# A change to a kernel

A Trainium2 kernel in raw Bass. Each change is traced through the code before it is run; then its result is given, and at the end why.

## The inputs

The reference program's inputs, by name, type and shape:

~~~text
x: float32 [64, 64, 512]
itok_B_0_7: int32 [64]
itok_B_0_6: int32 [64]
L0_cond_weights: float32 [8, 64, 64]
L0_ffn_w_gate_up: float32 [4096, 512]
L0_ffn_w_proj: float32 [512, 2048]
L1_cond_W: float32 [512, 512]
L1_cond_A: float32 [8, 16, 512]
L1_cond_Bm: float32 [8, 512, 16]
L1_cond_scalings: float32 [8]
L1_ffn_router_w: float32 [4096, 512]
L1_ffn_router_b: float32 [4096]
L1_ffn_expert_w: float32 [8, 512, 512]
L1_ffn_expert_b: float32 [8, 512]
~~~

## The kernel

This version passes the check below. Parts that the changes do not touch are left out, as marked.

~~~python
from contextlib import ExitStack
import concourse.bass as bass
from concourse import mybir
F32 = mybir.dt.float32
F32R = mybir.dt.float32r
BF16 = mybir.dt.bfloat16
I32 = mybir.dt.int32
U16 = mybir.dt.uint16
ALU = mybir.AluOpType
ACT = mybir.ActivationFunctionType
AX = mybir.AxisListType
P = 128
D = 512
DC = D // P
NB_SAMPLES = 64
C = 64
T = NB_SAMPLES * C
BLK = 512
SUB = BLK // P
NBLK = T // BLK
SPB = BLK // C
HID = 4 * D
HC = HID // P
GROUP = 64
E = 8
RANK = 16
NT = T // P
PT = 8
KT = 12
KD = 2
EPS = 1.1920928955078125e-07
SCALE_FLOOR = 1.0011717677116394e-08
UW = 2 * D
UNITS = [u for j in range(HC) for u in ([("up", j), ("down", j // 2)] if j % 2 == 0 else [("up", j)])]
NU = len(UNITS)
def units_of(j):
    return [k for k, u in enumerate(UNITS) if u == ("up", j) or (j % 2 == 0 and u == ("down", j // 2))]
FRONT_AT = {1: ("t0",), 2: ("t1",), 3: ("xa",), 5: ("h0",), 7: ("h1",)}
RING = 6
AHEAD = 2
GU_ORDER = []
FIRST = ["q0", "q1", "q2", "mix0@0", "mix1@0", "mix0@1", "mix1@1"]
for _j in range(HC):
    FIRST.append(f"gu{_j}@0")
    GU_ORDER.append((0, _j))
    if _j + 2 < HC:
        FIRST += [f"q{k}" for k in units_of(_j + 2)]
    if _j >= AHEAD:
        FIRST.append(f"gu{_j - AHEAD}@1")
        GU_ORDER.append((1, _j - AHEAD))
SECOND = ["ss"] + [f"gu{_j}" for _j in range(HC - AHEAD, HC)] + ["t0", "t1", "xa", "h0", "h1"]
GU_ORDER += [(1, _j) for _j in range(HC - AHEAD, HC)]
REST = ["mix0", "mix1", "ss"]
for _j in range(HC):
    REST.append(f"gu{_j}")
    REST += FRONT_AT.get(_j, ())
TAIL = ["ss", "t0", "t1", "xa", "h0", "h1"]
KEPT = list(range(HC - RING, HC - 1))
SECOND_ORDER = KEPT + list(range(HC - RING)) + [HC - 1]
def second_slot(p):
    if p == HC - 1:
        return (HC - 1) % RING
    return KEPT[p % len(KEPT)] % RING
def use(i, name):
    if isinstance(i, int):
        if i < 2 and f"{name}@{i}" in FIRST:
            n = FIRST.index(f"{name}@{i}")
        elif i == 0:
            n = FIRST.index(name)
        elif i == 1:
            n = len(FIRST) + SECOND.index(name)
        elif i == NBLK:
            n = len(FIRST) + len(SECOND) + (NBLK - 2) * len(REST) + TAIL.index(name)
        else:
            n = len(FIRST) + len(SECOND) + (i - 2) * len(REST) + REST.index(name)
        return n, n
    base = len(FIRST) + len(SECOND) - 2 * len(REST) + REST.index(name)
    return i * len(REST) + base, base
def gu_count(i, j):
    return GU_ORDER.index((i, j)) if isinstance(i, int) and i < 2 else i * HC + j
def first_block(i):
    return isinstance(i, int) and i == 0
assert len(REST) % 2 == 0 and len(FIRST) % 2 == 0 and len(SECOND) % 2 == 0
def build(nc, x, idx7, idx6, cond_w, w_ffn, WcT, AT, Bt, scal, rwT, rb, ewT, eb, out):
    h_dram = nc.dram_tensor("h_scratch", (NT, P, DC, 2, P), F32, kind="Internal").ap()
    lead_dram = nc.dram_tensor("lead_scratch", (NT, P, D), F32, kind="Internal").ap()
    code_dram = nc.dram_tensor("code_scratch", (NT, P, 2 * D), BF16, kind="Internal").ap()
    hid_dram = nc.dram_tensor("hid_scratch", (HC - RING, P, BLK), F32, kind="Internal").ap()
    x1_dram = nc.dram_tensor("x1_scratch", (T, D), F32, kind="Internal").ap()
    root = ExitStack()
    with root:
        def sb(name, shape, dt, ctx=root):
            return ctx.enter_context(nc.sbuf_tensor(name, shape, dt))
        def pb(name, shape, ctx=root, dt=F32):
            return ctx.enter_context(nc.psum_tensor(name, shape, dt))
        def sem(name):
            return root.enter_context(nc.semaphore(name))
# ... lines 98 to 102 left out
        py = ExitStack()
# ... lines 104 to 107 left out
        wc_lo = sb("wc_lo", [P, DC, D], F32R, pa)
        a_hi = sb("a_hi", [P, DC, P], F32R, pa)
        a_lo = sb("a_lo", [P, DC, P], F32R, pa)
        b_hi = sb("b_hi", [P, D], F32R, pa)
        b_lo = sb("b_lo", [P, D], F32R, pa)
# ... lines 113 to 116 left out
        hid1 = sb("hid1", [P, RING, BLK], F32, pa)
# ... lines 118 to 120 left out
        hid = sb("hid", [P, 2, BLK], F32, pa)
# ... lines 122 to 136 left out
        q_raw = sb("q_raw", [P, 3, UW], F32, pq)
# ... lines 138 to 160 left out
        HO = D // 2
# ... lines 162 to 174 left out
        L = sb("L", [P, 2, E, HO], F32, p2)
# ... lines 176 to 198 left out
        raw_small = sem("raw_small")
# ... lines 200 to 203 left out
        ident_ready = sem("ident_ready")
        w_hi_ready = sem("w_hi_ready")
        w_lo_ready = sem("w_lo_ready")
# ... lines 207 to 214 left out
        qraw_in = [sem(f"qraw_in{b}") for b in range(3)]
# ... lines 216 to 233 left out
        w_done = sem("w_done")
# ... lines 235 to 263 left out
        A_USES = len(FIRST) + len(SECOND) + (NBLK - 2) * len(REST) + len(TAIL)
        def l1_use(l, name):
            return use(l + 1, name)
        def act_halves(i, k):
            if isinstance(i, int) and i == 0:
                return k
            return 2 + (i - 1) * 6 + k
        def l1_halves(l, k):
            if isinstance(l, int) and l == NBLK - 1:
                return 2 + (NBLK - 1) * 6 + k
            return act_halves(l + 1, 2 + k)
        XB = x.rearrange("(i s p) t -> i p s t", s=SUB, p=P)
        X1B = x1_dram.rearrange("(i s p) t -> i p s t", s=SUB, p=P)
        HB = h_dram.rearrange("(i s) p c v k -> i c v p s k", s=SUB)
        HT = h_dram.rearrange("n p c v k -> n p (c v k)")
        OT = out.rearrange("(n p) d -> n p d", p=P)
        X1T = x1_dram.rearrange("(n p) d -> n p d", p=P)
        RWT = rwT.rearrange("(c p) (e o) -> e p c o", p=P, o=D)
        EWT = ewT.rearrange("(c p) (e o) -> e p c o", p=P, o=D)
        def one(ap, i):
            if isinstance(i, int):
                return ap[i]
            names = " ".join("abcdef"[:len(ap.shape) - 1])
            return ap[bass.ds(i, 1)].rearrange(f"z {names} -> (z a) {names[2:]}"
                                               .replace("(z a)", "(z a)"))
        @block.sync
        def _(sp):
            def gather_mix(i, w, done):
                for q in range(SPB):
                    v = sp.value_load(subject_i[0:1, bass.ds(i * SPB + q, 1)], min_val=0, max_val=E - 1)
                    r = (q % 2) * C
                    sp.dma_start(w[r:r + C, q // 2, r:r + C],
                                 cond_w[bass.ds(v * C, C), :]).then_inc(done, 16)
            def load_h(n, u):
                sp.dma_start(hb[:, u, :, :, :].bitcast(F32).rearrange("p c v k -> p (c v k)"), one(HT, n)).then_inc(hb_in[u], 16)
            def keep_hid(j):
                sp.wait_ge(drained, use(1, f"gu{j}")[0] + 1)
                sp.dma_start(hid_dram[j], hid1[:, j % RING, :]).then_inc(hid1_out[j % RING], 16)
            def fetch_hid(r):
                p = len(KEPT) + r
                sp.wait_ge(hid1_out[r % RING], 16 * (r // RING + 1))
                sp.wait_ge(lo_ready, HC + r + 1)
                sp.wait_ge(sq_ready, HC + r + 1)
                sp.dma_start(hid1[:, second_slot(p), :], hid_dram[r]).then_inc(hid1_in[second_slot(p)], 16)
            sp.dma_start(subject_i[:, :], idx7).then_inc(subject_in, 16)
            sp.dma_start(hid[:, 0, :].rearrange("p (c n) -> p c n", c=DC),
                         AT.rearrange("(c p) n -> p c n", p=P)).then_inc(raw_small, 16)
            sp.dma_start(hid[:, 1, :], Bt).then_inc(raw_small, 16)
            sp.wait_ge(dconst, 2)
            sp.wait_ge(subject_in, 16)
            gather_mix(0, mixw, mixw_in)
            sp.dma_start(x_res[:, :, :], one(XB, 1)).then_inc(xmix1_in, 16)
            gather_mix(1, mixw1, mixw1_in)
            sp.dma_start(idx_i[:, :], idx6).then_inc(small_in, 16)
            sp.dma_start(scal_sb[:, :], scal).then_inc(small_in, 16)
            for k in range(3, NU):
                sp.wait_ge(q_in, 2 * (k - 2))
                sp.dma_start(q_raw[:, k % 3, :], w_ffn[k]).then_inc(qraw_in[k % 3], 16)
                if k == 5:
                    sp.wait_ge(drained, use(1, "mix1")[0] + 1)
                    sp.dma_start(x_mix[:, :, :], WcT.rearrange("(c p) n -> p c n", p=P)).then_inc(raw_small, 16)
                    sp.dma_start(x_res[:, :, :], one(XB, 0)).then_inc(xres_in, 16)
                for j in range(HC - RING):
                    if k == units_of(j + RING)[0]:
                        keep_hid(j)
            for r in range(3):
                fetch_hid(r)
            sp.wait_ge(w_lo_ready, 3)
            sp.dma_start(x_mix[:, :, :], one(XB, 2)).then_inc(xmix_in, 16)
            gather_mix(2, mixw, mixw_in)
            for r in range(3, HC - RING):
                fetch_hid(r)
            with sp.Fori(3, NBLK) as i:
                mixed = sp.snap(use(i - 1, "mix1")[0] + 1)
                sp.wait_ge(drained, mixed)
                sp.dma_start(x_mix[:, :, :], one(XB, i)).then_inc(xmix_in, 16)
# ... lines 340 to 351 left out
            def spill(n, u):
                sp.dma_start(one(lead_dram, n), lead[:, u, :]).then_inc(spilled, 16)
                sp.dma_start(one(code_dram, n), slot_code[:, u, :, :].bitcast(BF16).rearrange("p a n -> p (a n)")).then_inc(spilled, 16)
            def load_choices(n, u):
                sp.dma_start(lead_in[:, u, :], one(lead_dram, n)).then_inc(spill_in[u], 16)
                sp.dma_start(code_in[:, u, :, :].rearrange("p a n -> p (a n)"), one(code_dram, n)).then_inc(spill_in[u], 16)
# ... lines 358 to 389 left out
            def ahead(n, u, wait):
                sp.wait_ge(bias_step, wait)
                sp.dma_start(xin[:, u, :], one(X1T, n + 2)).then_inc(x1_in[u], 16)
            def ahead_choices(n, u, wait):
                sp.wait_ge(summed, wait)
                load_choices(n + 3, 1 - u)
# ... lines 396 to 408 left out
        def _(pool):
            nc.gpsimd.iota(adapter_i[:, :], pattern=[[0, 1]], base=0, channel_multiplier=1).then_inc(consts, 1)
            nc.gpsimd.memset(ident[:, :], 0.0).then_inc(ident_ready, 1)
            pool.wait_ge(ident_ready, 1)
            nc.gpsimd.affine_select(out=ident[:, :], in_=ident[:, :], compare_op=ALU.not_equal, fill=1.0,
                                    base=0, pattern=[[-1, P]], channel_multiplier=1).then_inc(ident_ready, 1)
            nc.gpsimd.memset(minus_half[:, :], -0.5).then_inc(ident_ready, 1)
            pool.wait_ge(ident_ready, 3)
            def power(i):
                pool.wait_ge(drained, use(i + 1, "ss")[0] + 1)
                if not (isinstance(i, int) and i == 0):
                    pool.wait_ge(x1_ready, i * SUB)
                nc.gpsimd.tensor_tensor(inv[:, :], var[:, :], minus_half[:, :], ALU.pow).then_inc(inv_ready, 1)
            power(0)
            with pool.Fori(1, NBLK - 1) as i:
                power(i)
            power(NBLK - 1)
        @block.scalar
        def _(act):
            def small_weights():
                act.wait_ge(raw_small, 32)
                nc.scalar.activation(a_hi[:, :, :], hid[:, 0, :].rearrange("p (c n) -> p c n", c=DC), ACT.Copy).then_inc(w_hi_ready, 1)
                nc.scalar.activation(b_hi[:, :], hid[:, 1, :], ACT.Copy).then_inc(w_hi_ready, 1)
            def linear_weights():
                act.wait_ge(raw_small, 48)
                act.wait_ge(filled, use(1, f"gu{HC - 1}")[0] + 1)
                nc.scalar.activation(wc_hi[:, :, :], x_mix[:, :, :], ACT.Copy).then_inc(w_hi_ready, 1)
            def mix(i):
                y = y1_hi if isinstance(i, int) and i == 1 else y_hi
                for u in range(2):
                    n, s = use(i, f"mix{u}")
                    act.wait_ge(filled, n + 1)
                    nc.scalar.activation(y[:, 2 * u:2 * u + 2, :], slot[s % 2][:, :, :], ACT.Copy)\
                        .then_inc(act_half, 1)
            def quant_in(k):
                act.wait_ge(qraw_in[k % 3], 16 * (k // 3 + 1))
                if k >= 3:
                    act.wait_ge(q_done, k - 2)
                nc.scalar.activation(q_mag[:, k % 3, :], q_raw[:, k % 3, :], ACT.Abs).then_inc(q_in, 1)
                nc.scalar.activation(q_sign[:, k % 3, :], q_raw[:, k % 3, :], ACT.Sign).then_inc(q_in, 1)
            def quant_out(k):
                act.wait_ge(q_done, k + 1)
                what, j = UNITS[k]
                if what == "up":
                    nc.scalar.activation(wgu[:, :, 2 * j * P:(2 * j + 2) * P],
                                         q_res[:, k % 2, :].rearrange("p (c k) -> p c k", c=DC), ACT.Copy).then_inc(w_done, 1)
                else:
                    nc.scalar.activation(wpj[:, 2 * j:2 * j + 2, :],
                                         q_res[:, k % 2, :].rearrange("p (c k) -> p c k", c=2), ACT.Copy).then_inc(w_done, 1)
            def silu(i, j):
                n, s = use(i, f"gu{j}")
                act.wait_ge(filled, n + 1)
                if isinstance(i, int) and i < 2:
                    k = gu_count(i, j)
                    if k >= 2:
                        act.wait_ge(drained, use(GU_ORDER[k - 2][0], f"gu{GU_ORDER[k - 2][1]}")[0] + 1)
                else:
                    k = j
                    act.wait_ge(drained, (use(i, f"gu{j - 2}")[0] if j >= 2 else use(i, "mix0")[0]) + 1)
                nc.scalar.activation(gate[:, k % 2, :], slot[s % 2][:, 0, :], ACT.Silu).then_inc(gate_ready, 1)
            def high_and_square(i, j, h):
                if not (first_block(i) and j < 2):
                    act.wait_ge(proj_done, i * HC + (j - 1))
                nc.scalar.activation(hid_hi[:, j % 2, :], h, ACT.Copy).then_inc(hi_ready, 1)
                if not (first_block(i) and j == 0):
                    act.wait_ge(ss_ready, i * HC + j)
                nc.scalar.activation(sq[:, :], h, ACT.Square).then_inc(sq_ready, 1)
            def hidden(i, j):
                act.wait_ge(drained, use(i, f"gu{j}")[0] + 1)
                high_and_square(i, j, hid[:, j % 2, :])
            def second_hidden(p):
                j = SECOND_ORDER[p]
                if j in KEPT or j == HC - 1:
                    act.wait_ge(drained, use(1, f"gu{j}")[0] + 1)
                else:
                    act.wait_ge(hid1_in[second_slot(p)], 16 * (j // len(KEPT) + 1))
                high_and_square(1, p, hid1[:, second_slot(p), :])
            def turn(l, u):
                n, s = l1_use(l, f"t{u}")
                act.wait_ge(filled, n + 1)
                nc.scalar.activation(x1t_hi[:, 2 * u:2 * u + 2, :], slot[s % 2][:, :, :], ACT.Copy).then_inc(act_half, 1)
                if u == 1 and not (isinstance(l, int) and l == NBLK - 1):
                    act.wait_ge(x1_stored, (l + 1) * 16)
                    act.dma_start(x_res[:, :, :], one(XB, l + 1)).then_inc(xres_in, 16)
            def adapt(l):
                act.wait_ge(xa_masked, l + 1)
                nc.scalar.activation(xa_hi[:, :], xa[:, :], ACT.Copy).then_inc(xa_hi_ready, 1)
            def copy_h(l, u):
                n, s = l1_use(l, f"h{u}")
                act.wait_ge(filled, n + 1)
                if u == 1:
                    act.wait_ge(h_stored, l * 128 + 64)
                nc.scalar.activation(ht[:, :, 0, :], slot[s % 2][:, :, :], ACT.Copy).then_inc(act_half, 1)
            def send_h(l, u):
                n, s = l1_use(l, f"h{u}")
                act.wait_ge(drained, n + 1)
                for b in range(2):
                    for v in range(2):
                        dst = HB[l, 2 * u + b, v] if isinstance(l, int) else \
                            HB[bass.ds(l, 1), 2 * u + b, v].rearrange("z p s k -> (z p) s k")
                        act.dma_start(dst, ht[:, b, v, :].bitcast(F32).rearrange("p (s k) -> p s k", k=P))\
                            .then_inc(h_stored, 16)
            def store_h(l, u):
                copy_h(l, u)
                send_h(l, u)
            def store_x1(i):
                act.wait_ge(x1_ready, (i + 1) * SUB)
                act.dma_start(one(X1B, i), x_res[:, :, :]).then_inc(x1_stored, 16)
            for k in range(3):
                act.dma_start(q_raw[:, k % 3, :], w_ffn[k]).then_inc(qraw_in[k % 3], 16)
            act.dma_start(x_mix[:, :, :], one(XB, 0)).then_inc(xmix_in, 16)
            for k in range(3):
                quant_in(k)
            mix(0)
            quant_out(0)
            mix(1)
            small_weights()
            quant_in(3)
            for j in range(HC):
                if j == 0:
                    quant_out(1)
                silu(0, j)
                for k in units_of(j + 1):
                    quant_out(k)
                hidden(0, j)
                for k in units_of(j + 2):
                    if k + 1 < NU and k + 1 > 3:
                        quant_in(k + 1)
                if j >= AHEAD:
                    silu(1, j - AHEAD)
            second_hidden(0)
            for j in range(HC - AHEAD, HC):
                silu(1, j)
            linear_weights()
            store_x1(0)
            for p in range(1, HC):
                second_hidden(p)
                if p in (2, 3):
                    turn(0, p - 2)
                if p == 5:
                    adapt(0)
# ... lines 550 to 554 left out
            with act.Fori(2, NBLK) as i:
                mix(i)
                for j in range(HC):
                    silu(i, j)
# ... lines 559 to 570 left out
            def split_router(e):
                act.wait_ge(rraw_in[e], 16)
                nc.scalar.activation(rw_hi[:, e, :, :], rraw[:, e, :, :], ACT.Copy).then_inc(rhi, 1)
            act.wait_ge(proj_done, NBLK * HC)
            split_router(0)
# ... lines 576 to 591 left out
            def seed(s, b):
                nc.scalar.activation(plane[b][:, :, :], bias_sb[:, s, 2 * b:2 * b + 2, :], ACT.Copy).then_inc(seeded, 1)
            def evacuate(n, s, planes=range(4)):
                for b in planes:
                    act.wait_ge(plane_filled, n * PT + (4 * s + b + 1))
                    nc.scalar.activation(L[:, s, 2 * b:2 * b + 2, :], plane[b][:, :, :], ACT.Copy).then_inc(evac, 1)
                    if not (isinstance(n, int) and n == NT - 1 and s == 1):
                        act.wait_ge(evac, n * PT + (4 * s + b + 1))
                        seed(1 - s, b)
            def stand(n, s):
                act.wait_ge(tour, n * (2 * KT) + (s + 1) * KT)
                if not isinstance(n, int) or n * 2 + s > 1:
                    act.wait_ge(code_done, n * 2 + (s - 1))
                flat = L[:, s, :, :].rearrange("p e n -> p (e n)")
                nc.scalar.activation(sgn[:, s, :], flat, ACT.Sign).then_inc(signs, 1)
                act.wait_ge(signs, n * 4 + (2 * s + 1))
                nc.scalar.activation(sgn[:, s, :], sgn[:, s, :], ACT.Relu, scale=255.0, bias=one_col[:, :]).then_inc(signs, 1)
            def router(n, u):
                evacuate(n, 0)
                if not (isinstance(n, int) and n == 0):
                    stand(n - 1, 1)
                evacuate(n, 1)
                stand(n, 0)
            def weigh(n, u, trip):
                act.wait_ge(spill_in[u], trip * 32 + 32)
                if not (isinstance(n, int) and n < 2):
                    act.wait_ge(summed, n * E - E)
                nc.scalar.activation(wts[:, u, 0, :], lead_in[:, u, :], ACT.Sigmoid).then_inc(w_ready, 1)
                nc.scalar.activation(wts[:, u, 1, :], lead_in[:, u, :], ACT.Sigmoid, scale=-1.0).then_inc(w_ready, 1)
# ... lines 621 to 637 left out
            def split_expert(e):
                act.wait_ge(eraw_in[e], 16)
                nc.scalar.activation(ew_hi[:, e, :, :], eraw[:, e, :, :], ACT.Copy).then_inc(ehi, 1)
            evacuate(NT - 1, 0)
            stand(NT - 2, 1)
# ... lines 643 to 654 left out
            def store(n, u):
                act.wait_ge(exp_step, n * E + E)
                act.dma_start(one(OT, n), res[:, u, :]).then_inc(out_done[u], 16)
            def load_h(n, u):
                act.dma_start(hb[:, u, :, :, :].bitcast(F32).rearrange("p c v k -> p (c v k)"), one(HT, n)).then_inc(hb_in[u], 16)
# ... lines 660 to 666 left out
        @block.vector
        def _(dve):
            nc.vector.memset(mixw[:, :, :], 0.0).then_inc(dconst, 1)
            nc.vector.memset(mixw1[:, :, :], 0.0).then_inc(dconst, 1)
            nc.vector.memset(ones_col[:, :], 1.0).then_inc(dconst, 1)
            nc.vector.memset(group_mean[:, :], 0.0).then_inc(dconst, 1)
            dve.wait_ge(dconst, 4)
            for g in range(P // GROUP):
                o = slice(g * GROUP, (g + 1) * GROUP)
                nc.vector.memset(group_mean[o, o], 1.0 / GROUP).then_inc(dconst, 1)
            def small_weights():
                dve.wait_ge(w_hi_ready, 2)
                nc.vector.tensor_tensor(a_lo[:, :, :], hid[:, 0, :].rearrange("p (c n) -> p c n", c=DC),
                                        a_hi[:, :, :].bitcast(F32), ALU.subtract).then_inc(w_lo_ready, 1)
                nc.vector.tensor_tensor(b_lo[:, :], hid[:, 1, :], b_hi[:, :].bitcast(F32), ALU.subtract).then_inc(w_lo_ready, 1)
                dve.wait_ge(small_in, 32)
                dve.wait_ge(consts, 1)
                nc.vector.tensor_scalar(adapter_i[:, :], adapter_i[:, :], 4, None, ALU.logical_shift_right).then_inc(lm, 1)
                nc.vector.tensor_copy(lmask[:, :], idx_i[:, :]).then_inc(lm, 1)
                dve.wait_ge(lm, 2)
                nc.vector.tensor_copy(adapter_f[:, :], adapter_i[:, :]).then_inc(lm, 1)
                dve.wait_ge(lm, 3)
                nc.vector.tensor_scalar(lmask[:, :], lmask[:, :], adapter_f[:, 0:1], scal_sb[:, 0:1],
                                        ALU.is_equal, ALU.mult).then_inc(lm, 1)
            def linear_weights():
                dve.wait_ge(w_hi_ready, 3)
                nc.vector.tensor_tensor(wc_lo[:, :, :], x_mix[:, :, :], wc_hi[:, :, :].bitcast(F32), ALU.subtract).then_inc(w_lo_ready, 1)
            def mix(i):
                hi, lo = (y1_hi, y1_lo) if isinstance(i, int) and i == 1 else (y_hi, y_lo)
                for u in range(2):
                    n, s = use(i, f"mix{u}")
                    dve.wait_ge(act_half, act_halves(i, u) + 1)
                    nc.vector.tensor_tensor(lo[:, 2 * u:2 * u + 2, :], slot[s % 2][:, :, :],
                                            hi[:, 2 * u:2 * u + 2, :].bitcast(F32), ALU.subtract).then_inc(drained, 1)
            def quant(k):
                n, s = use(0, f"q{k}")
                dve.wait_ge(filled, n + 1)
                mag, sign, res_k = q_mag[:, k % 3, :], q_sign[:, k % 3, :], q_res[:, k % 2, :]
                nc.vector.tensor_scalar(q_scale[:, :], slot[s % 2][:, :, :].rearrange("p a n -> p (a n)"),
                                        SCALE_FLOOR, None, ALU.max).then_inc(drained, 1)
                dve.wait_ge(drained, n + 1)
                nc.vector.tensor_tensor(q_gap[:, :], q_scale[:, :], mag, ALU.subtract).then_inc(q_step, 1)
                if k >= 2:
                    dve.wait_ge(w_done, k - 1)
                dve.wait_ge(q_step, 4 * k + 1)
                nc.vector.tensor_tensor(res_k, q_gap[:, :], mag, ALU.add).then_inc(q_step, 1)
                nc.vector.tensor_tensor(q_gap[:, :], q_gap[:, :], mag, ALU.is_lt).then_inc(q_step, 1)
                dve.wait_ge(q_step, 4 * k + 3)
                nc.vector.tensor_tensor(res_k, res_k, q_gap[:, :], ALU.mult).then_inc(q_step, 1)
                dve.wait_ge(q_step, 4 * k + 4)
                dve.wait_ge(q_in, 2 * k + 2)
                nc.vector.tensor_tensor(res_k, res_k, sign, ALU.mult).then_inc(q_done, 1)
            def product(i, j):
                n, s = use(i, f"gu{j}")
                dve.wait_ge(gate_ready, gu_count(i, j) + 1)
                if not (first_block(i) and j < 2):
                    dve.wait_ge(sq_ready, i * HC + (j - 1))
                    dve.wait_ge(lo_ready, i * HC + (j - 1))
                elif j == 0:
                    dve.wait_ge(w_lo_ready, 2)
                g = gu_count(i, j) % 2 if isinstance(i, int) else j % 2
                nc.vector.tensor_tensor(hid[:, j % 2, :], gate[:, g, :], slot[s % 2][:, 1, :], ALU.mult).then_inc(drained, 1)
            def second_product(j):
                n, s = use(1, f"gu{j}")
                dve.wait_ge(gate_ready, gu_count(1, j) + 1)
                if j >= RING:
                    dve.wait_ge(hid1_out[j % RING], 16 * (j // RING))
                nc.vector.tensor_tensor(hid1[:, j % RING, :], gate[:, gu_count(1, j) % 2, :], slot[s % 2][:, 1, :],
                                        ALU.mult).then_inc(drained, 1)
            def low_and_squares(i, j, h):
                dve.wait_ge(hi_ready, i * HC + (j + 1))
                if not (first_block(i) and j < 2):
                    dve.wait_ge(proj_done, i * HC + (j - 1))
                nc.vector.tensor_tensor(hid_lo[:, j % 2, :], h, hid_hi[:, j % 2, :].bitcast(F32),
                                        ALU.subtract).then_inc(lo_ready, 1)
                dve.wait_ge(sq_ready, i * HC + (j + 1))
                if j == 0:
                    if not first_block(i):
                        dve.wait_ge(filled, use(i, "ss")[0] + 1)
                    nc.vector.tensor_copy(sumsq[:, :], sq[:, :]).then_inc(ss_ready, 1)
                else:
                    dve.wait_ge(ss_ready, i * HC + j)
                    nc.vector.tensor_tensor(sumsq[:, :], sumsq[:, :], sq[:, :], ALU.add).then_inc(ss_ready, 1)
            def hidden(i, j):
                product(i, j)
                low_and_squares(i, j, hid[:, j % 2, :])
            def second_hidden(p):
                low_and_squares(1, p, hid1[:, second_slot(p), :])
            def finish(i):
                n, s = use(i + 1, "ss")
                dve.wait_ge(filled, n + 1)
                dve.wait_ge(proj_done, (i + 1) * HC)
                if not (isinstance(i, int) and i == 0):
                    dve.wait_ge(inv_ready, i)
                nc.vector.tensor_scalar(var[:, :], slot[s % 2][:, 0, 0:SUB], 1.0 / HID, EPS, ALU.mult, ALU.add).then_inc(drained, 1)
                dve.wait_ge(inv_ready, i + 1)
                dve.wait_ge(xres_in, 16 * (i + 1))
                for k in range(SUB):
                    nc.vector.scalar_tensor_tensor(x_res[:, k, :], pj[k][:, :], inv[:, k:k + 1], x_res[:, k, :],
                                                   ALU.mult, ALU.add).then_inc(x1_ready, 1)
            def turn(l, u):
                n, s = l1_use(l, f"t{u}")
                dve.wait_ge(act_half, l1_halves(l, u) + 1)
                nc.vector.tensor_tensor(x1t_lo[:, 2 * u:2 * u + 2, :], slot[s % 2][:, :, :],
                                        x1t_hi[:, 2 * u:2 * u + 2, :].bitcast(F32), ALU.subtract).then_inc(drained, 1)
            def adapt(l):
                n, s = l1_use(l, "xa")
                dve.wait_ge(filled, n + 1)
                if isinstance(l, int):
                    m = lmask[:, l * SPB:(l + 1) * SPB]
                else:
                    m = lmask[:, bass.ds(l * SPB, SPB)]
                nc.vector.tensor_tensor(xa[:, :].rearrange("p (b c) -> p b c", c=C),
                                        slot[s % 2][:, 0, :].rearrange("p (b c) -> p b c", c=C),
                                        m.unsqueeze(2).to_broadcast([P, SPB, C]), ALU.mult).then_inc(xa_masked, 1)
                dve.wait_ge(xa_hi_ready, l + 1)
                nc.vector.tensor_tensor(xa_lo[:, :], xa[:, :], xa_hi[:, :].bitcast(F32), ALU.subtract).then_inc(drained, 1)
            def split_h(l, u):
                n, s = l1_use(l, f"h{u}")
                dve.wait_ge(act_half, l1_halves(l, 2 + u) + 1)
                nc.vector.tensor_tensor(ht[:, :, 1, :], slot[s % 2][:, :, :], ht[:, :, 0, :].bitcast(F32),
                                        ALU.subtract).then_inc(drained, 1)
            for k in range(3):
                quant(k)
            mix(0)
            mix(1)
            small_weights()
            for j in range(HC):
                product(0, j)
                units = units_of(j + 2)
                if units:
                    quant(units[0])
                low_and_squares(0, j, hid[:, j % 2, :])
                for k in units[1:]:
                    quant(k)
                if j >= AHEAD:
                    second_product(j - AHEAD)
            finish(0)
            for j in range(HC - AHEAD, HC):
                second_product(j)
            second_hidden(0)
            linear_weights()
            for p in range(1, HC):
                second_hidden(p)
                if p in (2, 3):
                    turn(0, p - 2)
                if p == 5:
                    adapt(0)
# ... lines 815 to 818 left out
            with dve.Fori(2, NBLK) as i:
                mix(i)
                finish(i - 1)
                for j in range(HC):
# ... lines 823 to 831 left out
            def split_router(e):
                dve.wait_ge(rhi, e + 1)
                nc.vector.tensor_tensor(rw_lo[:, e, :, :], rraw[:, e, :, :], rw_hi[:, e, :, :].bitcast(F32),
                                        ALU.subtract).then_inc(rlo, 1)
            finish(NBLK - 1)
            turn(NBLK - 1, 0)
# ... lines 838 to 852 left out
            FIELD = 0x7F800000
            FOLD = 0x7B80
            def highest(chosen):
                nc.vector.tensor_scalar(digits[:, 0, :].bitcast(I32), chosen.bitcast(I32), FIELD, None,
                                        ALU.bitwise_and).then_inc(dec, 1)
            def others(chosen):
                tt(digits[:, 1, :], chosen, digits[:, 0, :], ALU.subtract).then_inc(dec, 1)
            def keep(u, s):
                upper = digits[:, :, :].bitcast(U16).rearrange("p a (n b) -> p a n b", b=2)[:, :, :, 1]
                nc.vector.tensor_scalar(slot_code[:, u, :, s * HO:(s + 1) * HO], upper, FOLD, None,
                                        ALU.bitwise_and).then_inc(code_read, 1)
            def half(n, s, u, decode=True):
                cnt = [0]
                def step(ins):
                    ins.then_inc(tour, 1)
                    cnt[0] += 1
                def after(k):
                    dve.wait_ge(tour, n * (2 * KT) + (s * KT + k))
# ... lines 871 to 874 left out
                def before(k):
                    return n * (2 * KD) + ((s - 1) * KD + k)
# ... lines 877 to 903 left out
                if s == 0 and not (isinstance(n, int) and n < 2):
                    dve.wait_ge(spilled, n * 32 - 32)
                tt(lead[:, u, s * HO:(s + 1) * HO], m1[:, :], m2[:, :], ALU.subtract).then_inc(lead_ready, 1)
                if decode:
                    if s == 1 and not (isinstance(n, int) and n < 2):
# ... lines 909 to 912 left out
            def decode_last():
                k = (2 * NT - 1) * KD
                dve.wait_ge(code_done, 2 * NT)
                highest(code[1][:, 0, :])
                dve.wait_ge(dec, k + 1)
                others(code[1][:, 0, :])
                dve.wait_ge(dec, k + 2)
                keep(1, 1)
            def router(n, u):
                half(n, 0, u)
                half(n, 1, u)
            def total(n, e, k):
                if e == 0:
                    dve.wait_ge(w_ready, n * 2 + 2)
                if not (isinstance(n, int) and n == 0 and e == 0):
                    dve.wait_ge(summed, n * E + e)
                nc.vector.scalar_tensor_tensor(
                    lead_in[:, k % 2, :].bitcast(BF16).rearrange("p (a n) -> p a n", a=2), code_in[:, k % 2, :, :], float(2 ** (E - e)), wts[:, k % 2, :, :],
                    ALU.is_equal, ALU.mult, accum_out=c_ring[:, k, e:e + 1]).then_inc(summed, 1)
# ... lines 932 to 945 left out
            def split_expert(e):
                dve.wait_ge(ehi, e + 1)
                nc.vector.tensor_tensor(ew_lo[:, e, :, :], eraw[:, e, :, :], ew_hi[:, e, :, :].bitcast(F32),
                                        ALU.subtract).then_inc(elo, 1)
            for e in range(3):
                split_expert(e)
# ... lines 952 to 957 left out
            def bias(n, e, k, trip):
                u = k % 2
                if e == 0:
                    dve.wait_ge(x1_in[u], trip * 16)
                    dve.wait_ge(summed, n * E + E)
                else:
                    dve.wait_ge(bias_step, n * E + e)
                nc.vector.scalar_tensor_tensor(acc[:, u, :], eb_sb[:, e, :], c_ring[:, k, e:e + 1],
                                               (xin if e == 0 else acc)[:, u, :], ALU.mult, ALU.add).then_inc(bias_step, 1)
            def expert(n, e, k, trip):
                u = k % 2
                if e == 0:
                    dve.wait_ge(bias_step, n * E + E)
                else:
                    dve.wait_ge(exp_step, n * E + e)
                dve.wait_ge(ex_filled, n * E + (e + 1))
                if e == E - 1 and not (isinstance(n, int) and n < 2):
                    dve.wait_ge(out_done[u], trip * 16)
                nc.vector.scalar_tensor_tensor((res if e == E - 1 else acc)[:, u, :], ex[e][:, :], c_ring[:, k, e:e + 1],
                                               acc[:, u, :], ALU.mult, ALU.add).then_inc(exp_step, 1)
            def tile(n, k, pair):
                for e in range(E):
                    expert(n, e, k, pair)
                    if not isinstance(n, int) or n + 2 < NT:
                        total(n + 2, e, (k + 2) % 4)
                    if not isinstance(n, int) or n + 1 < NT:
                        bias(n + 1, e, (k + 1) % 4, pair + 1 + k % 2)
# ... lines 985 to 995 left out
        def _(pe):
            mm = nc.tensor.matmul
            def take(n):
                if not (isinstance(n, int) and n < 2):
                    pe.wait_ge(drained, n - 1)
            def mix(i):
                second = isinstance(i, int) and i == 1
                if second:
                    pe.wait_ge(xmix1_in, 16)
                    pe.wait_ge(mixw1_in, 16 * SPB)
                else:
                    pe.wait_ge(xmix_in, 16 if first_block(i) else i * 16)
                    pe.wait_ge(mixw_in, 16 * SPB if first_block(i) else i * (16 * SPB))
                data, w = (x_res, mixw1) if second else (x_mix, mixw)
                for u in range(2):
                    n, s = use(i, f"mix{u}")
                    take(n)
                    for b in range(2):
                        c = 2 * u + b
                        for k in range(SUB):
                            last = mm(slot[s % 2][:, b, k * P:(k + 1) * P], data[:, k, c * P:(c + 1) * P], w[:, k, :],
                                      start=True, stop=True)
                    last.then_inc(filled, 1)
            def quant(k):
                n, s = use(0, f"q{k}")
                take(n)
                pe.wait_ge(q_in, 2 * k + 1)
                for b in range(2):
                    last = mm(slot[s % 2][:, b, :], group_mean[:, :], q_mag[:, k % 3, b * D:(b + 1) * D], start=True, stop=True)
                last.then_inc(filled, 1)
            def gu(i, j):
                n, s = use(i, f"gu{j}")
                take(n)
                if j == 0:
                    pe.wait_ge(drained, use(i, "mix1")[0] + 1)
                if first_block(i):
                    pe.wait_ge(w_done, units_of(j)[-1] + 1)
                hi, lo = (y1_hi, y1_lo) if isinstance(i, int) and i == 1 else (y_hi, y_lo)
                for g in range(2):
                    r = 2 * j + g
                    for c in range(DC):
                        for v, y in enumerate((hi, lo)):
                            last = mm(slot[s % 2][:, g, :], wgu[:, c, r * P:(r + 1) * P], y[:, c, :],
                                      start=(c == 0 and v == 0), stop=(c == DC - 1 and v == 1))
                last.then_inc(filled, 1)
            def proj(i, j, w=None):
                w = j if w is None else w
                pe.wait_ge(lo_ready, i * HC + (j + 1))
                if j == 0 and not first_block(i):
                    pe.wait_ge(x1_ready, i * SUB)
                for k in range(SUB):
                    for v, h in enumerate((hid_hi, hid_lo)):
                        last = mm(pj[k][:, :], h[:, j % 2, k * P:(k + 1) * P], wpj[:, w, :],
                                  start=(j == 0 and v == 0), stop=(j == HC - 1 and v == 1))
                last.then_inc(proj_done, 1)
            def squares(i):
                n, s = use(i + 1, "ss")
                take(n)
                pe.wait_ge(ss_ready, (i + 1) * HC)
                for k in range(SUB):
                    last = mm(slot[s % 2][:, 0, k:k + 1], sumsq[:, k * P:(k + 1) * P], ones_col[:, :], start=True, stop=True)
                last.then_inc(filled, 1)
            def turn(l, u):
                pe.wait_ge(x1_ready, (l + 1) * SUB)
                n, s = l1_use(l, f"t{u}")
                take(n)
                for b in range(2):
                    c = 2 * u + b
                    for k in range(SUB):
                        last = nc.tensor.transpose(slot[s % 2][:, b, k * P:(k + 1) * P],
                                                   x_res[:, k, c * P:(c + 1) * P], ident[:, :])
                last.then_inc(filled, 1)
            def adapt(l):
                n, s = l1_use(l, "xa")
                take(n)
                pe.wait_ge(drained, l1_use(l, "t1")[0] + 1)
                prods = [(w, y, c) for c in range(DC) for w, y in ((a_hi, x1t_hi), (a_hi, x1t_lo), (a_lo, x1t_hi))]
                for q, (w, y, c) in enumerate(prods):
                    last = mm(slot[s % 2][:, 0, :], w[:, c, :], y[:, c, :], start=(q == 0), stop=(q == len(prods) - 1))
                last.then_inc(filled, 1)
            def linear(l, u):
                n, s = l1_use(l, f"h{u}")
                take(n)
                for b in range(2):
                    o = slice((2 * u + b) * P, (2 * u + b + 1) * P)
                    q = 0
                    for c in range(DC):
                        for w, y in ((wc_hi, x1t_hi), (wc_hi, x1t_lo), (wc_lo, x1t_hi)):
                            mm(slot[s % 2][:, b, :], w[:, c, o], y[:, c, :], start=(q == 0), stop=False)
                            q += 1
                    if u == 0 and b == 0:
                        pe.wait_ge(drained, l1_use(l, "xa")[0] + 1)
                    mm(slot[s % 2][:, b, :], b_hi[:, o], xa_hi[:, :], start=False, stop=False)
                    mm(slot[s % 2][:, b, :], b_hi[:, o], xa_lo[:, :], start=False, stop=False)
                    last = mm(slot[s % 2][:, b, :], b_lo[:, o], xa_hi[:, :], start=False, stop=True)
                last.then_inc(filled, 1)
            pe.wait_ge(dconst, 4 + P // GROUP)
            for k in range(3):
                quant(k)
            mix(0)
            mix(1)
            pe.wait_ge(ident_ready, 2)
            for j in range(HC):
                gu(0, j)
                for k in units_of(j + 2):
                    quant(k)
                if j >= AHEAD:
                    gu(1, j - AHEAD)
                if j >= 1:
                    proj(0, j - 1)
            proj(0, HC - 1)
            squares(0)
            for j in range(HC - AHEAD, HC):
                gu(1, j)
            for p in range(HC - 1):
                proj(1, p, SECOND_ORDER[p])
                if p in (1, 2):
                    turn(0, p - 1)
                if p == 4:
                    adapt(0)
                if p == 6:
                    linear(0, 0)
                if p == 9:
                    linear(0, 1)
            with pe.Fori(2, NBLK) as i:
                mix(i)
                proj(i - 1, HC - 1)
                squares(i - 1)
# ... lines 1124 to 1144 left out
            def codes(n, s):
                pe.wait_ge(signs, n * 4 + (2 * s + 2))
                if not (isinstance(n, int) and n == 0):
                    pe.wait_ge(code_read, n * 2 + (s - 1))
                for e in range(E):
                    last = mm(code[s][:, 0, :], pow_id[:, e, :], sgn[:, s, e * HO:(e + 1) * HO],
                              start=(e == 0), stop=(e == E - 1))
                last.then_inc(code_done, 1)
# ... lines 1153 to 1204 left out
def kernel(**inputs):
# ... lines 1206 to 1209 left out
    up = g["L0_ffn_w_gate_up"].reshape(2, HC, P, DC, P).transpose(1, 4, 3, 0, 2).reshape(HC, P, UW)
    down = g["L0_ffn_w_proj"].reshape(D, HC // 2, 2, P).transpose(1, 3, 2, 0).reshape(HC // 2, P, UW)
# ... lines 1212 to 1228 left out
    for name, a in laid_out.items():
        a = np.ascontiguousarray(a)
        arrays[f"in_{name}"] = a
        args.append(nc.dram_tensor(f"in_{name}", a.shape, mybir.dt.from_np(a.dtype), kind="ExternalInput").ap())
    args.append(nc.dram_tensor("out_0", (T, D), F32, kind="ExternalOutput").ap())
# ... lines 1234 to 1237 left out
~~~

## The check

Each version is built for the chip and then run in the instruction-level simulator with its race detector on. The run must end, and the outputs must be finite and agree with the reference within bounds. A version can fail by a data race, a semaphore race, a deadlock, NaN or inf, wrong values, a read of memory that it has not written, or a refusal by the build. The simulator fills memory that was never written with NaN and refuses most reads of bytes that still belong to an earlier tile.

## Change 1, to the kernel above

~~~diff
--- before.py
+++ after.py
@@ -39,12 +39,19 @@
 RING = 6
 AHEAD = 2
 GU_ORDER = []
-FIRST = ["q0", "q1", "q2", "mix0@0", "mix1@0", "mix0@1", "mix1@1"]
+FIRST = ["q0", "mix0@0", "mix1@0", "q1"]
+def quant_at(j):
+    if j < 2:
+        return [2 * j + 2, 2 * j + 3]
+    return units_of(j + 2) if j + 2 < HC else []
+def quant_before(j):
+    return quant_at(j - 1) if j else [1]
 for _j in range(HC):
     FIRST.append(f"gu{_j}@0")
     GU_ORDER.append((0, _j))
-    if _j + 2 < HC:
-        FIRST += [f"q{k}" for k in units_of(_j + 2)]
+    FIRST += [f"q{k}" for k in quant_at(_j)]
+    if _j == 1:
+        FIRST += ["mix0@1", "mix1@1"]
     if _j >= AHEAD:
         FIRST.append(f"gu{_j - AHEAD}@1")
         GU_ORDER.append((1, _j - AHEAD))
@@ -306,14 +313,14 @@
                 sp.wait_ge(sq_ready, HC + r + 1)
                 sp.dma_start(hid1[:, second_slot(p), :], hid_dram[r]).then_inc(hid1_in[second_slot(p)], 16)
             sp.dma_start(subject_i[:, :], idx7).then_inc(subject_in, 16)
-            sp.dma_start(hid[:, 0, :].rearrange("p (c n) -> p c n", c=DC),
-                         AT.rearrange("(c p) n -> p c n", p=P)).then_inc(raw_small, 16)
-            sp.dma_start(hid[:, 1, :], Bt).then_inc(raw_small, 16)
             sp.wait_ge(dconst, 2)
             sp.wait_ge(subject_in, 16)
             gather_mix(0, mixw, mixw_in)
             sp.dma_start(x_res[:, :, :], one(XB, 1)).then_inc(xmix1_in, 16)
             gather_mix(1, mixw1, mixw1_in)
+            sp.dma_start(hid1[:, RING - 2, :].rearrange("p (c n) -> p c n", c=DC),
+                         AT.rearrange("(c p) n -> p c n", p=P)).then_inc(raw_small, 16)
+            sp.dma_start(hid1[:, RING - 1, :], Bt).then_inc(raw_small, 16)
             sp.dma_start(idx_i[:, :], idx6).then_inc(small_in, 16)
             sp.dma_start(scal_sb[:, :], scal).then_inc(small_in, 16)
             for k in range(3, NU):
@@ -427,8 +434,8 @@
         def _(act):
             def small_weights():
                 act.wait_ge(raw_small, 32)
-                nc.scalar.activation(a_hi[:, :, :], hid[:, 0, :].rearrange("p (c n) -> p c n", c=DC), ACT.Copy).then_inc(w_hi_ready, 1)
-                nc.scalar.activation(b_hi[:, :], hid[:, 1, :], ACT.Copy).then_inc(w_hi_ready, 1)
+                nc.scalar.activation(a_hi[:, :, :], hid1[:, RING - 2, :].rearrange("p (c n) -> p c n", c=DC), ACT.Copy).then_inc(w_hi_ready, 1)
+                nc.scalar.activation(b_hi[:, :], hid1[:, RING - 1, :], ACT.Copy).then_inc(w_hi_ready, 1)
             def linear_weights():
                 act.wait_ge(raw_small, 48)
                 act.wait_ge(filled, use(1, f"gu{HC - 1}")[0] + 1)
@@ -514,26 +521,26 @@
             def store_x1(i):
                 act.wait_ge(x1_ready, (i + 1) * SUB)
                 act.dma_start(one(X1B, i), x_res[:, :, :]).then_inc(x1_stored, 16)
-            for k in range(3):
-                act.dma_start(q_raw[:, k % 3, :], w_ffn[k]).then_inc(qraw_in[k % 3], 16)
+            act.dma_start(q_raw[:, 0, :], w_ffn[0]).then_inc(qraw_in[0], 16)
             act.dma_start(x_mix[:, :, :], one(XB, 0)).then_inc(xmix_in, 16)
-            for k in range(3):
-                quant_in(k)
+            for k in range(1, 3):
+                act.dma_start(q_raw[:, k, :], w_ffn[k]).then_inc(qraw_in[k], 16)
+            quant_in(0)
+            quant_in(1)
             mix(0)
             quant_out(0)
-            mix(1)
-            small_weights()
-            quant_in(3)
+            quant_in(2)
             for j in range(HC):
-                if j == 0:
-                    quant_out(1)
                 silu(0, j)
-                for k in units_of(j + 1):
+                for k in quant_before(j):
                     quant_out(k)
                 hidden(0, j)
-                for k in units_of(j + 2):
-                    if k + 1 < NU and k + 1 > 3:
+                for k in quant_at(j):
+                    if k + 1 < NU:
                         quant_in(k + 1)
+                if j == 1:
+                    mix(1)
+                    small_weights()
                 if j >= AHEAD:
                     silu(1, j - AHEAD)
             second_hidden(0)
@@ -676,9 +683,9 @@
                 nc.vector.memset(group_mean[o, o], 1.0 / GROUP).then_inc(dconst, 1)
             def small_weights():
                 dve.wait_ge(w_hi_ready, 2)
-                nc.vector.tensor_tensor(a_lo[:, :, :], hid[:, 0, :].rearrange("p (c n) -> p c n", c=DC),
+                nc.vector.tensor_tensor(a_lo[:, :, :], hid1[:, RING - 2, :].rearrange("p (c n) -> p c n", c=DC),
                                         a_hi[:, :, :].bitcast(F32), ALU.subtract).then_inc(w_lo_ready, 1)
-                nc.vector.tensor_tensor(b_lo[:, :], hid[:, 1, :], b_hi[:, :].bitcast(F32), ALU.subtract).then_inc(w_lo_ready, 1)
+                nc.vector.tensor_tensor(b_lo[:, :], hid1[:, RING - 1, :], b_hi[:, :].bitcast(F32), ALU.subtract).then_inc(w_lo_ready, 1)
                 dve.wait_ge(small_in, 32)
                 dve.wait_ge(consts, 1)
                 nc.vector.tensor_scalar(adapter_i[:, :], adapter_i[:, :], 4, None, ALU.logical_shift_right).then_inc(lm, 1)
@@ -722,13 +729,13 @@
                 if not (first_block(i) and j < 2):
                     dve.wait_ge(sq_ready, i * HC + (j - 1))
                     dve.wait_ge(lo_ready, i * HC + (j - 1))
-                elif j == 0:
-                    dve.wait_ge(w_lo_ready, 2)
                 g = gu_count(i, j) % 2 if isinstance(i, int) else j % 2
                 nc.vector.tensor_tensor(hid[:, j % 2, :], gate[:, g, :], slot[s % 2][:, 1, :], ALU.mult).then_inc(drained, 1)
             def second_product(j):
                 n, s = use(1, f"gu{j}")
                 dve.wait_ge(gate_ready, gu_count(1, j) + 1)
+                if j in (RING - 2, RING - 1):
+                    dve.wait_ge(w_lo_ready, 2)
                 if j >= RING:
                     dve.wait_ge(hid1_out[j % RING], 16 * (j // RING))
                 nc.vector.tensor_tensor(hid1[:, j % RING, :], gate[:, gu_count(1, j) % 2, :], slot[s % 2][:, 1, :],
@@ -786,19 +793,20 @@
                 dve.wait_ge(act_half, l1_halves(l, 2 + u) + 1)
                 nc.vector.tensor_tensor(ht[:, :, 1, :], slot[s % 2][:, :, :], ht[:, :, 0, :].bitcast(F32),
                                         ALU.subtract).then_inc(drained, 1)
-            for k in range(3):
-                quant(k)
+            quant(0)
             mix(0)
-            mix(1)
-            small_weights()
+            quant(1)
             for j in range(HC):
                 product(0, j)
-                units = units_of(j + 2)
+                units = quant_at(j)
                 if units:
                     quant(units[0])
                 low_and_squares(0, j, hid[:, j % 2, :])
                 for k in units[1:]:
                     quant(k)
+                if j == 1:
+                    mix(1)
+                    small_weights()
                 if j >= AHEAD:
                     second_product(j - AHEAD)
             finish(0)
@@ -1029,7 +1037,7 @@
                 if j == 0:
                     pe.wait_ge(drained, use(i, "mix1")[0] + 1)
                 if first_block(i):
-                    pe.wait_ge(w_done, units_of(j)[-1] + 1)
+                    pe.wait_ge(w_done, UNITS.index(("up", j)) + 1)
                 hi, lo = (y1_hi, y1_lo) if isinstance(i, int) and i == 1 else (y_hi, y_lo)
                 for g in range(2):
                     r = 2 * j + g
@@ -1041,6 +1049,8 @@
             def proj(i, j, w=None):
                 w = j if w is None else w
                 pe.wait_ge(lo_ready, i * HC + (j + 1))
+                if first_block(i):
+                    pe.wait_ge(w_done, UNITS.index(("down", j // 2)) + 1)
                 if j == 0 and not first_block(i):
                     pe.wait_ge(x1_ready, i * SUB)
                 for k in range(SUB):
@@ -1090,19 +1100,20 @@
                     last = mm(slot[s % 2][:, b, :], b_lo[:, o], xa_hi[:, :], start=False, stop=True)
                 last.then_inc(filled, 1)
             pe.wait_ge(dconst, 4 + P // GROUP)
-            for k in range(3):
-                quant(k)
+            quant(0)
             mix(0)
-            mix(1)
-            pe.wait_ge(ident_ready, 2)
+            quant(1)
             for j in range(HC):
                 gu(0, j)
-                for k in units_of(j + 2):
+                for k in quant_at(j):
                     quant(k)
+                if j == 1:
+                    mix(1)
                 if j >= AHEAD:
                     gu(1, j - AHEAD)
                 if j >= 1:
                     proj(0, j - 1)
+            pe.wait_ge(ident_ready, 2)
             proj(0, HC - 1)
             squares(0)
             for j in range(HC - AHEAD, HC):
~~~

### Trace

1. Hunks in order.
 - Constants: `FIRST` becomes q0, mix0@0, mix1@0, q1, then gu/quant entries, with mix0@1 and mix1@1 after `_j == 1`. `quant_at` and `quant_before` are new.
 - SP: AT and Bt are staged in `hid1` slots 4 and 5 instead of `hid`, and after the gathers (`raw_small`).
 - ACT `small_weights`: reads those `hid1` slots.
 - ACT main order: `q_raw` DMAs reordered; `mix(1)` and `small_weights()` move to the end of trip j=1; the `quant_in`/`quant_out` schedule changes.
 - DVE: `small_weights` reads `hid1`; the `w_lo_ready` wait moves from `product` to `second_product`; the main order follows `FIRST`.
 - PE: `gu` waits for its up unit only, `proj` waits for its down unit (`w_done`); the main order follows `FIRST`; the `ident_ready` wait moves later.

2. Units. Even j has up and down, odd j only up, so up0=0, down0=1, up1=2, up2=3, down1=4, up3=5, up4=6, down2=7, up5=8, and so on to up15=23. `quant_at(0)`=[2,3], `quant_at(1)`=[4,5], `quant_at(2)`=[6,7], `quant_at(3)`=[8], `quant_at(13)`=[23], `quant_at(14)`=[]. Every unit appears once, counting q0 and q1 at the head.

3. Indices in `FIRST`: q0 0, mix0@0 1, mix1@0 2, q1 3, gu0@0 4, q2 5, q3 6, gu1@0 7, q4 8, q5 9, mix0@1 10, mix1@1 11, gu2@0 12, q6 13, q7 14, gu0@1 15. The length is 24+4+16+14 = 58, even as before, so later slot parities are unchanged.

4. Do the engines follow these indices? PE issues quant(0), mix(0), quant(1), gu(0,0), quant 2 and 3, gu(0,1), quant 4 and 5, mix(1), proj(0,0), gu(0,2), quant 6 and 7, gu(1,0). DVE drains quant(0), mix(0) twice, quant(1), product(0,0), quant 2, 3, product(0,1), quant 4, 5, mix(1) twice. Both match, so the `filled` and `drained` numbers name the intended uses.

5. Weight waits. `gu(0,0)` waits `w_done` ≥ 1, the copy of unit 0; `gu(0,1)` waits ≥ 3; `proj(0,0)` waits ≥ 2, down0. ACT performs `quant_out` in order 0, 1, 2, 3, ..., so each count names the right copy. Closed.

6. Staging in `hid1`. Slots 4 and 5 are first overwritten by `second_product(4)` and `(5)`, which wait `w_lo_ready` ≥ 2; the two low subtractions are the DVE's last readers and follow `w_hi_ready` ≥ 2, the ACT reads. The `hid` buffer no longer has a DMA writer, so dropping the wait in `product(0,0)` exposes nothing. `ident` is next read by `turn`, which comes after the moved wait.

7. ACT, first trips. `quant_in(0)` and `quant_in(1)` need only the ACT's own DMAs. `mix(0)` follows PE. `quant_out(0)` needs `q_done` ≥ 1. `quant_in(2)` brings `q_in` to 6. Trip j=0: `silu(0,0)`, `quant_out(1)`, `hidden(0,0)`, then `quant_in(3)` and `quant_in(4)`.
 SP issues k=3 on `q_in` ≥ 2, k=4 on ≥ 4, k=5 on ≥ 6, so `qraw_in[0]`, `[1]` and `[2]` all reach 32. The other conditions, `q_done` ≥ 1 and ≥ 2, come from quant(0) and quant(1).

8. Could DVE stall in trips 0 or 1? quant(2) needs `w_done` ≥ 1; quant(3) needs ≥ 2, from `quant_out(1)`, which precedes `hidden(0,0)` on ACT. quant(4) needs ≥ 3, `quant_out(2)`, after `silu(0,1)`. `hidden(0,1)` needs `drained` ≥ 8, product(0,1). quant(5) needs ≥ 4, `quant_out(3)`, which needs only quant(3). Its `q_in` counts come from `quant_in(5)`, with `qraw_in[2]` ≥ 32 and `q_done` ≥ 3. So ten uses drain: `drained` reaches 10 (indices 0 to 9). No stall there.

9. End of trip j=1 on ACT: `for k in quant_at(j): if k + 1 < NU: quant_in(k + 1)` with [4,5] gives `quant_in(5)` and `quant_in(6)`, and only then `if j == 1: mix(1)`. What does `quant_in(6)` need? `act.wait_ge(qraw_in[k % 3], 16 * (k // 3 + 1))` is `qraw_in[0]` ≥ 48. The increments are 16 from the ACT DMA of unit 0, 16 from SP k=3 and 16 from SP k=6. The third must come from SP k=6.

10. Does SP reach k=6? Its loop is not altered. After issuing the k=5 DMA it runs `if k == 5: sp.wait_ge(drained, use(1, "mix1")[0] + 1)`. The name resolves to `mix1@1`, now index 11, so the wait is for `drained` ≥ 12. In the old order that index was 6 and the wait 7, and ACT issued `mix(1)` right after `quant_out(0)`, ahead of every `quant_in` that needs an SP load.

11. Who supplies `drained` 11 and 12? Only DVE `mix(1)`, uses 10 and 11. It waits `dve.wait_ge(act_half, act_halves(i, u) + 1)`, that is `act_half` ≥ 3 and ≥ 4. Those increments come from ACT `mix(1)`, which stands behind `quant_in(6)` in ACT's program. Could later DVE work raise `drained` instead? DVE executes in order and is parked in `mix(1)`.

12. The ring is closed: ACT `quant_in(6)` waits for SP's k=6 DMA; SP waits for `drained` ≥ 12; DVE waits for `act_half` ≥ 3; ACT cannot issue `mix(1)`. PE can fill mix0@1 and mix1@1 at best, and raises none of these semaphores. No timing escapes it, since every link is program order or a semaphore.

13. Remaining places. Could a race show earlier? `q_mag` and `q_sign` reuse is held by `q_done` ≥ k-2, `q_raw` reuse by `q_in` ≥ 2(k-2), `q_res` by `w_done` ≥ k-1, and the PSUM slots by `take(n)`. `x_mix` is overwritten only after the very wait that blocks. `x_res` holds block 1 until after the same wait. The early part shows no unordered access. experts, half, kernel and router are partly left out, but they lie off this ring.

14. Weighing: the ring in steps 9 to 12 is certain on every schedule and is met in the second trip of the first block; nothing earlier competes. The forecast is a deadlock, with SP, ACT and DVE waiting on each other.

Verdict before the run: it deadlocks (chance of passing: 2 in 100).

### Result

The version deadlocked.

~~~text
DeadlockException: Deadlock detected!
simulate(): machine quiescent with 46 timeline(s) still parked — deadlock:
  core 0 I-2403: parked on SemWait { wait: SyncWait { sync_type: semaphore, id: 132, ant_name: Some("gate_ready"), wait_mode: sem_ge_imm, wait_value: Some(2), wait_reg: None }, receive_overhead_ns: 7 }
  core 0 I-323: parked on SemWait { wait: SyncWait { sync_type: semaphore, id: 130, ant_name: Some("drained"), wait_mode: sem_ge_imm, wait_value: Some(12), wait_reg: None }, receive_overhead_ns: 0 }
  core 0 I-4925: parked on SemWait { wait: SyncWait { sync_type: semaphore, id: 147, ant_name: Some("w_done"), wait_mode: sem_ge_imm, wait_value: Some(3), wait_reg: None }, receive_overhead_ns: 29 }
[cut]
~~~

## Trying a fix

The printed parks, before the cut, are `gate_ready` 2 (I-2403), `drained` 12 (I-323) and `w_done` 3 (I-4925). By value they are DVE `product(0, 1)`, SP after k=5 and PE `gu(0, 1)`. `quant_before(1)` is [2, 3], so ACT runs `silu(0, 1)` before `quant_out(2)`. That silu needs `gu(0, 1)` filled, while the gu needs unit 2 copied. Steps 5 and 8 missed this order; the line at fault is `return quant_at(j - 1) if j else [1]`. Unit 2 must leave in trip 0; later up units are already a trip early. The ring of steps 9 to 12 lies behind it: with SP's wait left at `k == 5`, `mix(1)` must precede `quant_in(6)`. Placing `small_weights` before `mix(1)` also orders Wc's `raw_small` increments after its wait for 32.

~~~diff
--- before.py
+++ after.py
@@ -46,5 +46,7 @@
     return units_of(j + 2) if j + 2 < HC else []
 def quant_before(j):
-    return quant_at(j - 1) if j else [1]
+    if j < 2:
+        return [[1, 2], [3]][j]
+    return quant_at(j - 1)
 for _j in range(HC):
     FIRST.append(f"gu{_j}@0")
@@ -537,9 +539,9 @@
                 hidden(0, j)
                 for k in quant_at(j):
+                    if k == 5:
+                        small_weights()
+                        mix(1)
                     if k + 1 < NU:
                         quant_in(k + 1)
-                if j == 1:
-                    mix(1)
-                    small_weights()
                 if j >= AHEAD:
                     silu(1, j - AHEAD)
~~~

`quant_out(2)` needs only DVE `quant(2)`, which follows `product(0, 0)` and precedes the wait on `hidden(0, 0)`, so `w_done` reaches 3 before `silu(0, 1)`. In trip 1 `quant_in(5)` lets `quant(5)` finish, `mix(1)` then raises `drained` to 12, and SP supplies unit 6. The new order keeps all counts. The remaining risk is a hazard that the stall hid, for instance in the `hid1` staging or in a left-out line; the recount finds none. Chance of passing: 87 in 100.

The patched version passed the check.

The pass confirms the two edits together, not the unit-2 edit, the `mix(1)` edit or the `small_weights` order alone; the patched version was not run on a chip. It cures both rings by program order and keeps the change's aim. It also adds an order: `mix(1)` now stands behind the wait for `raw_small` ≥ 32, which opening the rings did not need. The printed code shows no other place to mend.

## Why change 1 failed

The rule comes from the code: a wait cannot be met by an increment queued behind an instruction that depends on the waiter. It decides both rings. Before the change, trip 0 ran `units_of(1)`, that is `quant_out(2)`, ahead of `silu(0, 1)`, and `mix(1)` preceded `quant_in(3)`. A chip would hang too; the Trainium skill's page on debugging hangs lists unsatisfiable semaphore waits as a cause.

The trace in hindsight. The outcome was reached by a wrong first cause: the ring of steps 9 to 12 is never entered.
- Step 5, "Closed": the counts are right, but the order of ACT's instructions around them was not checked.
- Step 8, "`drained` reaches 10" and "No stall there": it reaches 7, indices 0 to 6.
- Step 11, "parked in `mix(1)`": DVE is parked in `product(0,1)`.
- Step 12, "PE can fill mix0@1 and mix1@1 at best": PE stops at `gu(0,1)`, with `filled` at 7.
- Step 14, "nothing earlier competes": the PE–ACT ring comes first, at the start of trip 1. For the same reason the ring of steps 9 to 12 is not "met in the second trip": SP and DVE wait downstream of PE and ACT, which wait on each other.

The SP ring is a genuine second fault by the code; alone it was not run.

To carry over. When a change moves a wait, or an instruction that its count needs, check that no instruction ahead of the one that raises the semaphore, on its engine, depends on what follows that wait, directly or through other engines; a correct count alone does not settle it.
